# A change to a kernel

A Trainium2 kernel in raw Bass for eight cores. Each change is traced through the code before it is run; then its result is given, and at the end why.

## The inputs

From the reference program:

~~~python
kernel_name = 'mk_recurrent_d1_jaxref_1024_50e3e6'
def setup_inputs(seed: int = 0):
    np.random.seed(seed)
    _w = jnp.asarray
    def _L0_attn_setup():
        import jax, jax.numpy as jnp
        import numpy as np
        N_HEADS = 8
        HEAD_DIM = 128
        D_MODEL = N_HEADS * HEAD_DIM
        B, T = (4, 4096)
        FORGET_LB = 0.9
        RMS_EPS = 1e-06
        def _rmsnorm(x, w):
            var = jnp.mean(x * x, axis=-1, keepdims=True)
            return x * jax.lax.rsqrt(var + RMS_EPS) * w
        key = jax.random.key(seed)
        ks = jax.random.split(key, 4)
        x = jax.random.normal(ks[0], (B, T, D_MODEL), dtype=jnp.float32)
        norm_w = jnp.ones((D_MODEL,), dtype=jnp.float32)
        w_forget = jax.random.normal(ks[1], (D_MODEL, D_MODEL), dtype=jnp.float32) * 0.02
        w_input = jax.random.normal(ks[2], (D_MODEL, D_MODEL), dtype=jnp.float32) * 0.02
        w_output = jax.random.normal(ks[3], (D_MODEL, D_MODEL), dtype=jnp.float32) * 0.02
        return {'x': x, 'norm_w': norm_w, 'w_forget': w_forget, 'w_input': w_input, 'w_output': w_output}
    _L0_attn_in = _L0_attn_setup()
    def _L0_ffn_setup():
        import jax, jax.numpy as jnp
        import numpy as np
        H = 1024
        I = 4096
        E = 4
        LN_EPS = 1e-12
        def _layer_norm(x, gamma, beta, eps=LN_EPS):
            mu = jnp.mean(x, axis=-1, keepdims=True)
            var = jnp.mean(jnp.square(x - mu), axis=-1, keepdims=True)
            return (x - mu) * jax.lax.rsqrt(var + eps) * gamma + beta
        key = jax.random.key(seed)
        ks = jax.random.split(key, 8)
        B, S = (4, 512)
        scale = 0.02
        return {'hidden_states': jax.random.normal(ks[0], (B, S, H), jnp.float32), 'W_router': jax.random.normal(ks[1], (H, E), jnp.float32) * scale, 'W1': jax.random.normal(ks[2], (E, H, I), jnp.float32) * scale, 'b1': jax.random.normal(ks[3], (E, I), jnp.float32) * scale, 'Wo': jax.random.normal(ks[4], (I, H), jnp.float32) * scale, 'bo': jax.random.normal(ks[5], (H,), jnp.float32) * scale, 'ln_gamma': jnp.ones((H,), jnp.float32), 'ln_beta': jnp.zeros((H,), jnp.float32)}
    _L0_ffn_in = _L0_ffn_setup()
    _d = {
        "L0_attn_x": _L0_attn_in["x"],
        "L0_attn_norm_w": _L0_attn_in["norm_w"],
        "L0_attn_w_forget": _L0_attn_in["w_forget"],
        "L0_attn_w_input": _L0_attn_in["w_input"],
        "L0_attn_w_output": _L0_attn_in["w_output"],
        "L0_ffn_W_router": _L0_ffn_in["W_router"],
        "L0_ffn_W1": _L0_ffn_in["W1"],
        "L0_ffn_b1": _L0_ffn_in["b1"],
        "L0_ffn_Wo": _L0_ffn_in["Wo"],
        "L0_ffn_bo": _L0_ffn_in["bo"],
        "L0_ffn_ln_gamma": _L0_ffn_in["ln_gamma"],
        "L0_ffn_ln_beta": _L0_ffn_in["ln_beta"],
    }
    _x0 = _d["L0_attn_x"]
    _d["L0_attn_x"] = jax.random.normal(jax.random.fold_in(jax.random.key(seed), 1), (16, 2048, 1024), dtype=_x0.dtype)
    del _x0
    return _d
~~~

## The kernel

This version passes the check below. Parts that the changes do not touch are left out, as marked.

~~~python
import contextlib
import numpy as np
import concourse.bass as bass
import concourse.mybir as mybir
from concourse.bass_utils import run_bass_kernel_spmd
F32 = mybir.dt.float32
BF16 = mybir.dt.bfloat16
I32 = mybir.dt.int32
AF = mybir.ActivationFunctionType
OP = mybir.AluOpType
AX = mybir.AxisListType
D = 1024
KC = 8
T = 4096
TT = 512
NT = 8
SUB = 4
NB = 32
I_FF = 4096
IC = 32
E = 4
SL = 8
CH = 4
SW = 384
NSLOT = (T + E * (SW - 1)) // SW
SB = SW // 128
NBK = SB * NSLOT
NR = 3
ROW = T + SW
ES = CH * 128
# ... lines 31 to 33 left out
FORGET_LB = 0.9
ROUND = 12582912.0
XG = 12
KB = 1024
OFF_C, OFF_W1, OFF_XT, OFF_ST, OFF_LO = 17 * KB, 31 * KB, 95 * KB, 179 * KB, 206 * KB
W1BANKS = [0, 1, 2, 7, 3, 4]
FC = 3
NWB = len(W1BANKS)
BEGIN = ["T0", "R0", "C", "F", "W", "V0", "O"]
SUMS_FROM = {2: 3, 3: 11, 4: 16, 5: 23, 6: 28, 7: 35}
PE_AT = {q: [] for q in range(NT * KC)}
SUMS_AT = {1: [(1, 0), (1, 1)], 2: [(1, 2), (1, 3)]}
STAT_AT, ROOT_AT, XR_AT, XN_AT = {2: 1}, {3: 1}, {3: [(1, 0)], 4: [(1, 1)]}, {6: (1, 0), 7: (1, 1)}
PE_AT[5] += [("T", 1, 0), ("T", 1, 1)]
PE_AT[6] += [("T", 1, 2), ("T", 1, 3), ("T", 1, 4)]
PE_AT[7] += [("T", 1, 5), ("T", 1, 6), ("T", 1, 7)]
PE_AT[9].append(("R", 1))
for _t, _q in SUMS_FROM.items():
    for _i in range(4):
        SUMS_AT.setdefault(_q + _i, []).append((_t, _i))
        PE_AT[_q + 7 + _i] += [("T", _t, 2 * _i), ("T", _t, 2 * _i + 1)]
    STAT_AT[_q + 3], ROOT_AT[_q + 4] = _t, _t
# ... lines 56 to 59 left out
    PE_AT[8 * _t - 1].append(("V", _t))
PE_AT[50].append(("S", 1))
PE_AT[57].append(("S", 2))
PE_AT[62].append(("S", 3))
SORT_AT = {48: 1, 51: 2, 52: 3, 53: 4, 54: 5, 55: 6, 58: 7, 59: 8, 63: 9}
def counts():
    tr, vl = {}, {}
    for step in BEGIN:
        if step[0] == "T":
            for k in range(KC):
                tr["T", int(step[1]), k] = len(tr)
        elif step[0] in "RV":
            vl[step[0], int(step[1])] = len(vl)
    for q in range(NT * KC):
        if q >= KC:
            tr["Y", q // KC - 1, q % KC] = len(tr)
        for what in PE_AT[q]:
            if what[0] == "T":
                tr[what] = len(tr)
            else:
                vl[what] = len(vl)
    for b in range(NBK):
        if b == 2 * SB:
            for i in range(KC):
                tr["Y", NT - 1, i] = len(tr)
        for i in range(2):
            tr["G", b, i] = len(tr)
    return tr, vl
def build_core():
    nc = bass.Bass("TRN2", target_bir_lowering=False)
    xin = nc.dram_tensor("x", [T, D], F32, kind="ExternalInput").ap()
    wf = nc.dram_tensor("wf", [D, D], F32, kind="ExternalInput").ap()
    wiw = nc.dram_tensor("wiw", [D, D], F32, kind="ExternalInput").ap()
    wow = nc.dram_tensor("wow", [D, D], F32, kind="ExternalInput").ap()
    norw = nc.dram_tensor("norw", [D], F32, kind="ExternalInput").ap()
    wr = nc.dram_tensor("wr", [D, E], F32, kind="ExternalInput").ap()
    w1 = nc.dram_tensor("w1", [E, D, I_FF], F32, kind="ExternalInput").ap()
    b1 = nc.dram_tensor("b1", [E, I_FF], F32, kind="ExternalInput").ap()
    wo = nc.dram_tensor("wo", [I_FF, D], F32, kind="ExternalInput").ap()
    bo = nc.dram_tensor("bo", [D], F32, kind="ExternalInput").ap()
    gam = nc.dram_tensor("gam", [D], F32, kind="ExternalInput").ap()
    bet = nc.dram_tensor("bet", [D], F32, kind="ExternalInput").ap()
    out = nc.dram_tensor("out", [T, D], F32, kind="ExternalOutput").ap()
    xnr = nc.dram_tensor("xnr", [T, D], BF16, kind="Internal").ap()
    ysr = nc.dram_tensor("ysr", [T, D], BF16, kind="Internal").ap()
    inter = nc.dram_tensor("inter", [NT, 128, IC, TT], BF16, kind="Internal").ap()
    at_ = {"c": OFF_C}
    def place(name, shape, dt, off):
        return nc.alloc_sbuf_tensor_at(name, shape, dt, offset=off)
    def cst(name, shape, dt):
        size = int(np.prod(shape[1:])) * (2 if dt == BF16 else 4)
        off = at_["c"]
        at_["c"] = off + (size + 31) // 32 * 32
        assert at_["c"] <= OFF_W1
        return place(name, shape, dt, off)
# ... lines 115 to 126 left out
    norw_cm = cst("norw_cm", [128, KC], F32)
# ... lines 128 to 148 left out
    wfT = place("wfT", [128, KC * D], BF16, OFF_XT)
    woT = place("woT", [128, KC * D], BF16, OFF_XT + 16 * KB)
    xrT = [place("xrT%d" % i, [128, KC * TT], BF16, OFF_XT + 32 * KB + 8 * KB * i) for i in range(4)]
    wi_nat = place("wi_nat", [128, KC * D], BF16, OFF_XT + 48 * KB)
    r_slot = place("r_slot", [128, NB * 2 * NBK], BF16, OFF_XT + 64 * KB)
    r_unit = place("r_unit", [128, NB * 2 * NB], BF16, OFF_XT + 70 * KB)
    f_sb = [place("f_sb%d" % i, [128, TT], F32, OFF_ST + 2 * KB * i) for i in range(4)]
    o_sb = [place("o_sb%d" % i, [128, TT], F32, OFF_ST + 8 * KB + 2 * KB * i) for i in range(4)]
    u_sb = [place("u_sb%d" % i, [128, TT], F32, OFF_ST + 16 * KB + 2 * KB * i) for i in range(2)]
    s_sb = [place("s_sb%d" % i, [128, TT], F32, OFF_ST + 20 * KB + 2 * KB * i) for i in range(2)]
    wow_nat = place("wow_nat", [128, KC * D], BF16, OFF_ST)
    ytm = [place("ytm%d" % h, [128, SUB * TT], BF16, OFF_XT + 74 * KB + 4 * KB * h) for h in range(2)]
    hidx = place("hidx", [128, KC * 128], F32, OFF_ST + 16 * KB)
    wf_nat = place("wf_nat", [128, KC * D], BF16, OFF_LO)
    work = place("work", [128, 512], F32, OFF_ST + 24 * KB)
    bias_step = place("bias_step", [128, NSLOT * IC], F32, OFF_XT + 82 * KB)
    yfm = [place("yfm0", [128, KC * TT], BF16, OFF_LO), place("yfm1", [128, KC * TT], BF16, OFF_LO + 8 * KB)]
# ... lines 166 to 183 left out
    with es:
        bank = [es.enter_context(nc.psum_tensor("bank%d" % i, [128, TT], F32)) for i in range(8)]
        pj = bank[0:3]
        vb = bank[3:5]
        tr = [bank[5].bitcast(BF16), bank[6].bitcast(BF16)]
        wt = [bank[i].bitcast(BF16) for i in range(3)]
        vl = bank[7]
        def sem(name):
            return es.enter_context(nc.semaphore(name))
        d_x = [sem("d_x0"), sem("d_x1")]
        d_wr, d_wi = sem("d_wr"), sem("d_wi")
        d_wf, d_wo = [sem("d_wf0"), sem("d_wf1")], [sem("d_wo0"), sem("d_wo1")]
# ... lines 196 to 205 left out
        v_cst, v_norm, v_y, v_wv = sem("v_cst"), sem("v_norm"), sem("v_y"), sem("v_wv")
# ... lines 207 to 210 left out
        a_acc, a_root, a_g, a_rms = sem("a_acc"), sem("a_root"), sem("a_g"), sem("a_rms")
        tr_R, tr_F = [sem("tr_R0"), sem("tr_R1")], [sem("tr_F0"), sem("tr_F1")]
        vl_R, vl_F = sem("vl_R"), sem("vl_F")
        pj_R, pj_F = [sem("pj_R%d" % i) for i in range(3)], [sem("pj_F%d" % i) for i in range(3)]
        vb_R, vb_F = [sem("vb_R0"), sem("vb_R1")], [sem("vb_F0"), sem("vb_F1")]
        cs_R, wv_R = sem("cs_R"), sem("wv_R")
        wt_R, wt_F = [sem("wt_R%d" % i) for i in range(3)], [sem("wt_F%d" % i) for i in range(3)]
        w_R, w_F = [sem("w_R%d" % i) for i in range(NWB)], [sem("w_F%d" % i) for i in range(NWB)]
        u_R = sem("u_R")
        TR, VL = counts()
        def nth(n, of):
            return n // of + 1
        def g_of(s, ch, j):
            if s == 0 and ch < FC:
                return FC * j + ch
            return (s * CH + ch) * NSLOT + j
        NG1 = SL * CH * NSLOT
        def stored(r, rows):
            return 16 * len(range(r, rows, NR))
        with nc.Block() as block:
            @block.sync
            def _(sy):
                def load_x(t):
                    if t >= 2:
                        sy.wait_ge(v_norm, t - 1)
                    sy.dma_start(
                        out=x_buf[t % 2][:, :].rearrange("p (s d) -> p s d", s=SUB),
                        in_=xin[t * TT:(t + 1) * TT, :].rearrange("(s p) d -> p s d", p=128),
                    ).then_inc(d_x[t % 2], 16)
                def store_xn(t):
                    sy.wait_ge(v_norm, t + 1)
                    sy.dma_start(
                        out=xnr[t * TT:(t + 1) * TT, :].rearrange("(s p) d -> p s d", p=128),
                        in_=xn[:, :].rearrange("p (s d) -> p s d", s=SUB),
                    ).then_inc(d_xn, 16)
                def store_y(t, h):
                    for i in (4 * h + 2, 4 * h + 3):
                        n = TR["Y", t, i]
                        sy.wait_ge(tr_F[n % 2], nth(n, 2))
                    sy.dma_start(
                        out=ysr[t * TT:(t + 1) * TT, h * TT:(h + 1) * TT].rearrange("(s p) d -> p s d", p=128),
                        in_=ytm[h][:, :].rearrange("p (s d) -> p s d", s=SUB),
                    ).then_inc(d_y[h], 16)
                load_x(0)
                sy.dma_start(out=b1nat[:, :], in_=b1[:, :].rearrange("e (c p) -> (e c) p", p=128)).then_inc(d_cst, 16)
                sy.dma_start(out=nornat[:, :], in_=norw[:].rearrange("(k p) -> k p", p=128)).then_inc(d_cst, 16)
                store_xn(0)
                sy.wait_ge(d_wo[0], 16)
                load_x(1)
                sy.wait_ge(d_wo[1], 16)
                load_x(2)
                for q in range(NT * KC):
                    if q in XN_AT and XN_AT[q][1] == 1:
                        t = XN_AT[q][0]
                        store_xn(t)
                        if t + 2 < NT:
# ... lines 267 to 274 left out
                for c in range(IC):
                    last = g_of(c // CH, c % CH, NSLOT - 1)
                    sy.wait_ge(w_F[last % NWB], nth(last, NWB))
                    sy.dma_start(
                        out=inter[:, :, c, :].rearrange("t p n -> p t n"),
# ... lines 280 to 297 left out
                for t in range(1, NT):
                    for h in range(2):
                        if t >= 2:
                            sy.wait_ge(u_R, 4 * (t - 1))
                        sy.dma_start(out=it[t % 2][h][:, :], in_=inter[t, :, 16 * h:16 * h + 16, :]).then_inc(d_it[t % 2][h], 16)
                sy.wait_ge(d_out[0], 16 * (NB // 2))
                sy.wait_ge(d_out[1], 16 * (NB // 2))
            @block.gpsimd
            def _(g):
# ... lines 307 to 313 left out
                g.drain().then_inc(g_prep, 1)
                g.dma_start(out=wr_bf[:, :].rearrange("p (k e) -> p k e", k=KC),
                            in_=wr[:, :].rearrange("(k p) e -> p k e", p=128)).then_inc(d_wr, 16)
                for h in range(2):
                    g.dma_start(out=wf_nat[:, h * 4 * D:(h + 1) * 4 * D].rearrange("p (j k) -> p j k", j=4),
                                in_=wf[h * TT:(h + 1) * TT, :].rearrange("(j p) k -> p j k", p=128)).then_inc(d_wf[h], 16)
                g.dma_start(out=wi_nat[:, :].rearrange("p (j k) -> p j k", j=KC),
                            in_=wiw[:, :].rearrange("(j p) k -> p j k", p=128)).then_inc(d_wi, 16)
                for h in range(2):
                    g.dma_start(out=wow_nat[:, h * 4 * D:(h + 1) * 4 * D].rearrange("p (j k) -> p j k", j=4),
                                in_=wow[h * TT:(h + 1) * TT, :].rearrange("(j p) k -> p j k", p=128)).then_inc(d_wo[h], 16)
                def fmax(n):
                    gf = 2 * n
                    g.wait_ge(pj_F[gf % 3], nth(gf, 3))
                    g.tensor_scalar(f_sb[n % 4][:, :], f_sb[n % 4][:, :], 2.0, FORGET_LB, OP.min, OP.max).then_inc(g_fmax, 1)
                def gather(b):
                    if b == 0:
                        g.wait_ge(v_idx, 1)
                        g.wait_ge(d_xn, 16 * NT)
                    if b >= XG:
                        last = TR["G", b - XG, 1]
                        g.wait_ge(tr_R[last % 2], nth(last, 2))
                    g.indirect_dma_start(
                        out=xg[b % XG][:, :], out_offset=None, in_=xnr[:, :],
                        in_offset=bass.IndirectOffsetOnAxis(ap=idx_s[:, b:b + 1], axis=0),
                    ).then_inc(d_g[b % XG], 16)
                def load_rows(s, k):
                    g.dma_start(
                        out=w1k[s % 2][k][:, :].rearrange("p (e i) -> p e i", e=E),
                        in_=w1[:, k * 128:(k + 1) * 128, s * ES:(s + 1) * ES].rearrange("e p i -> p e i"),
                    ).then_inc(d_w1[s % 2], 16)
                def load_w1(s):
                    for k in range(KC):
                        load_rows(s, k)
# ... lines 348 to 393 left out
                def scatter(n):
                    g.wait_ge(v_o, n + 1)
                    g.indirect_dma_start(out=out[:, :], out_offset=bass.IndirectOffsetOnAxis(ap=idx_u[:, n:n + 1], axis=0),
                                         in_=zv[n % 2][:, :], in_offset=None).then_inc(d_out[n % 2], 16)
                for h in range(2):
                    g.wait_ge(d_y[h], 16 * NT)
                for n in range(3):
                    gather_unit(n)
# ... lines 402 to 413 left out
                g.wait_ge(d_out[1], 16 * (NB // 2))
            @block.tensor
            def _(te):
                def fill_tr(n):
                    if n >= 2:
                        te.wait_ge(tr_F[n % 2], n // 2)
                def emptied_tr(last):
                    te.wait_ge(tr_F[last % 2], nth(last, 2))
                    te.wait_ge(tr_F[(last - 1) % 2], nth(last - 1, 2))
                def fill_vl(step):
                    if VL[step] >= 1:
                        te.wait_ge(vl_F, VL[step])
                def do_T(t, k):
                    n = TR["T", t, k]
                    te.wait_ge(v_xr, t + 1)
                    fill_tr(n)
                    for sub in range(SUB):
                        ins = te.transpose(tr[n % 2][:, sub * 128:(sub + 1) * 128],
                                           xr[t % 2][:, sub * D + k * 128:sub * D + (k + 1) * 128], ident_bf[:, :])
                    ins.then_inc(tr_R[n % 2], 1)
                def do_R(t):
                    emptied_tr(TR["T", t, KC - 1])
                    if t == 0:
                        te.wait_ge(d_wr, 16)
                    fill_vl(("R", t))
                    for sub in range(SUB):
                        for k in range(KC):
                            ins = te.matmul(vl[:, sub * E:(sub + 1) * E],
                                            xrT[t % 4][:, k * TT + sub * 128:k * TT + (sub + 1) * 128],
                                            wr_bf[:, k * E:(k + 1) * E], start=(k == 0), stop=(k == KC - 1))
                    ins.then_inc(vl_R, 1)
                def do_wT(step, nat, landed):
                    for h in range(2):
                        te.wait_ge(landed[h], 16)
                        for k in range(KC):
                            n = (16 if step == "O" else 0) + KC * h + k
                            if n >= 3:
                                te.wait_ge(wt_F[n % 3], n // 3)
                            for i in range(4):
                                j = 4 * h + i
                                ins = te.transpose(wt[n % 3][:, i * 128:(i + 1) * 128],
                                                   nat[:, j * D + k * 128:j * D + (k + 1) * 128], ident_bf[:, :])
                            ins.then_inc(wt_R[n % 3], 1)
                def do_C():
                    te.wait_ge(d_cst, 32)
                    te.transpose(vb[0][:, 0:128], b1nat[:, :], ident_f[:, :])
                    te.transpose(vb[0][:, 128:128 + KC], nornat[:, :], ident_f[0:KC, 0:KC]).then_inc(cs_R, 1)
                def do_W():
                    te.wait_ge(d_wi, 16)
                    for k in range(KC):
                        for h in range(KC):
                            ins = te.matmul(vb[1][:, k * KC + h:k * KC + h + 1],
                                            wi_nat[:, h * D + k * 128:h * D + (k + 1) * 128], ones_bf[:, 0:1],
                                            start=True, stop=True)
                    ins.then_inc(wv_R, 1)
                def do_V(t):
                    fill_vl(("V", t))
                    if t == 0:
                        te.wait_ge(v_wv, 1)
                    else:
                        emptied_tr(TR["T", t, KC - 1])
                    for k in range(KC):
                        ins = te.matmul(vl[:, :], wvp[:, k * 128:(k + 1) * 128], xrT[t % 4][:, k * TT:(k + 1) * TT],
                                        start=(k == 0), stop=(k == KC - 1))
                    ins.then_inc(vl_R, 1)
                def do_Y(t, i):
                    h, sub = i // 4, i % 4
                    te.wait_ge(v_y, KC * t + 4 * (h + 1))
                    n = TR["Y", t, i]
                    fill_tr(n)
                    for j in range(4):
                        c = 4 * h + j
                        ins = te.transpose(tr[n % 2][:, j * 128:(j + 1) * 128],
                                           yfm[t % 2][:, c * TT + sub * 128:c * TT + (sub + 1) * 128], ident_bf[:, :])
                    ins.then_inc(tr_R[n % 2], 1)
                def do_S(i):
                    fill_vl(("S", i))
# ... lines 491 to 494 left out
                    else:
                        te.wait_ge(v_pos, i - 1)
                        of, nh = (r_slot, NBK) if i == 2 else (r_unit, NB)
                        for b in range(NB):
                            ins = te.matmul(vl[:, 0:2 * nh], oh_lo[:, b * 128:(b + 1) * 128],
                                            of[:, b * 2 * nh:(b + 1) * 2 * nh], start=(b == 0), stop=(b == NB - 1))
                    ins.then_inc(vl_R, 1)
                def do_chunk(q):
                    t, c = q // KC, q % KC
                    for which, wT in ((0, wfT), (1, woT)):
                        g_ = 2 * q + which
                        if g_ >= 3:
                            te.wait_ge(pj_F[g_ % 3], g_ // 3)
                        for k in range(KC):
                            ins = te.matmul(pj[g_ % 3][:, :], wT[:, k * D + c * 128:k * D + (c + 1) * 128],
                                            xrT[t % 4][:, k * TT:(k + 1) * TT], start=(k == 0), stop=(k == KC - 1))
                        ins.then_inc(pj_R[g_ % 3], 1)
                    if c == 0:
                        te.wait_ge(vl_F, VL["V", t] + 1)
                    if q >= 2:
                        te.wait_ge(vb_F[q % 2], q // 2)
                    te.matmul(vb[q % 2][:, :], sel_bf[:, c * 128:(c + 1) * 128], vs_bf[t % 2][:, :],
                              start=True, stop=True).then_inc(vb_R[q % 2], 1)
                    if t > 0:
                        do_Y(t - 1, c)
                    for what in PE_AT[q]:
                        if what[0] == "T":
                            do_T(what[1], what[2])
                        elif what[0] == "R":
                            do_R(what[1])
                        elif what[0] == "V":
                            do_V(what[1])
                        else:
                            do_S(what[1])
                te.wait_ge(v_cst, 1)
                for k in range(KC):
                    do_T(0, k)
                do_R(0)
                do_C()
                do_wT("F", wf_nat, d_wf)
                do_W()
                do_V(0)
                do_wT("O", wow_nat, d_wo)
                for n in range(29, 32):
                    te.wait_ge(wt_F[n % 3], nth(n, 3))
                er = []
                for q in range(NT * KC):
                    do_chunk(q)
                    if q >= 57:
                        for j in range(2 * (q - 57), 2 * (q - 57) + 2):
                            r = te.alloc_register("expert%d" % j)
                            te.reg_load(r, eoff_i[0:1, j:j + 1])
                            er.append(r)
                def do_G(j, h):
                    b = SB * j + h
                    te.wait_ge(d_g[b % XG], 16 * (b // XG + 1))
                    for kq in range(2):
                        n = TR["G", b, kq]
                        fill_tr(n)
                        for q in range(4):
                            k = 4 * kq + q
                            ins = te.transpose(tr[n % 2][:, q * 128:(q + 1) * 128],
                                               xg[b % XG][:, k * 128:(k + 1) * 128], ident_bf[:, :])
                        ins.then_inc(tr_R[n % 2], 1)
                for i in range(3):
                    last = 2 * KC * NT - 1 - i
                    te.wait_ge(pj_F[last % 3], nth(last, 3))
                te.wait_ge(vl_F, len(VL))
                def first(s, ch, j):
                    n = g_of(s, ch, j)
                    if n >= NWB:
                        te.wait_ge(w_F[n % NWB], n // NWB)
                    elif n >= 4:
                        te.wait_ge(vb_F[n - 4], NT * KC // 2)
                    v = bass.RuntimeValue.of_register_unchecked(
                        er[j], min_val=0, max_val=3 * ES, guaranteed_mod_val=0, out_of_modulus=1 << s)
                    held = []
                    if ch > 0:
                        v = v + ch * 128
                        held.append(te.to_reg(v))
                    held.append(te.to_reg(v * 2))
                    for k in range(KC):
                        ins = te.matmul(bank[W1BANKS[n % NWB]][:, 0:SW], w1k[s % 2][k][:, bass.ds(v, 128)],
                                        xT[:, (j * KC + k) * SW:(j * KC + k + 1) * SW],
                                        start=(k == 0), stop=(k == KC - 1))
                        te.free_register(bass.RegisterHandle(name=ins.ins.ins[1].regref, engine=te.engine))
                    ins.then_inc(w_R[n % NWB], 1)
                    for r in held:
                        te.free_register(r)
# ... lines 584 to 605 left out
                def second(u, c, half, b):
                    return te.matmul(bank[2 * (u % 4) + half][:, :],
                                     it[b][c // 16][:, (c % 16) * TT + (u % 4) * 128:(c % 16) * TT + (u % 4) * 128 + 128],
                                     wo_sb[c // 16][:, (c % 16) * D + half * TT:(c % 16) * D + (half + 1) * TT],
                                     start=(c == 0), stop=(c == IC - 1))
# ... lines 611 to 649 left out
            def _(sc):
# ... lines 651 to 664 left out
                def root(t):
                    sc.wait_ge(v_var, t + 1)
                    sc.activation(stt[t % 2][:, 20:28], stt[t % 2][:, 20:28], AF.Sqrt).then_inc(a_root, 1)
                def ev_T(t, k):
                    n = TR["T", t, k]
                    sc.wait_ge(tr_R[n % 2], nth(n, 2))
                    sc.copy(xrT[t % 4][:, k * TT:(k + 1) * TT], tr[n % 2][:, 0:TT]).then_inc(tr_F[n % 2], 1)
                def ev_wT(step, dst):
                    for i in range(1, 16, 2):
                        n = i + (16 if step == "O" else 0)
                        h, k = i // KC, i % KC
                        sc.wait_ge(wt_R[n % 3], nth(n, 3))
                        sc.activation(dst[:, k * D + h * TT:k * D + (h + 1) * TT], wt[n % 3][:, 0:TT], AF.Identity,
                                      scale=norw_cm[:, k:k + 1]).then_inc(wt_F[n % 3], 1)
                def ev_R(t):
                    sc.wait_ge(vl_R, VL["R", t] + 1)
                    sc.copy(lg_all[:, t * SUB * E:(t + 1) * SUB * E], vl[:, 0:SUB * E]).then_inc(vl_F, 1)
                def ev_V(t):
                    sc.wait_ge(vl_R, VL["V", t] + 1)
                    sc.copy(vs_bf[t % 2][:, :], vl[:, :]).then_inc(vl_F, 1)
                def ev_Y(t, i):
                    h, sub = i // 4, i % 4
                    if t > 0 and sub == 0:
                        sc.wait_ge(d_y[h], 16 * t)
                    n = TR["Y", t, i]
                    sc.wait_ge(tr_R[n % 2], nth(n, 2))
                    sc.copy(ytm[h][:, sub * TT:(sub + 1) * TT], tr[n % 2][:, 0:TT]).then_inc(tr_F[n % 2], 1)
                def do_chunk(q):
                    for which, dst in ((0, f_sb), (1, o_sb)):
                        g_ = 2 * q + which
                        sc.wait_ge(pj_R[g_ % 3], nth(g_, 3))
                        if q >= 4 and which == 0:
                            sc.wait_ge(v_y, q - 3)
                        sc.activation(dst[q % 4][:, :], pj[g_ % 3][:, :], AF.Sigmoid).then_inc(pj_F[g_ % 3], 1)
                    if q >= KC:
                        ev_Y(q // KC - 1, q % KC)
                    for what in PE_AT[q]:
                        if what[0] == "T":
                            ev_T(what[1], what[2])
                        elif what[0] == "R":
                            ev_R(what[1])
                        elif what[0] == "V":
                            ev_V(what[1])
                    for tile_part in SUMS_AT.get(q, []):
                        sums(*tile_part)
                    if q in ROOT_AT:
                        root(ROOT_AT[q])
                for part in range(4):
                    sums(0, part)
                root(0)
                for k in range(KC):
                    ev_T(0, k)
                ev_R(0)
                sc.wait_ge(v_cm, 1)
                ev_wT("F", wfT)
                ev_V(0)
                ev_wT("O", woT)
                for q in range(NT * KC):
                    do_chunk(q)
                def ev_G(j, h, half):
                    n = TR["G", SB * j + h, half]
                    if j == 12 and h == 0:
                        for i in range(2):
                            sc.wait_ge(d_y[i], 16 * NT)
                    sc.wait_ge(tr_R[n % 2], nth(n, 2))
                    sc.copy(xT[:, j * KC * SW:(j + 1) * KC * SW].rearrange("p (k n) -> p k n", k=KC)
                            [:, 4 * half:4 * half + 4, h * 128:(h + 1) * 128],
                            tr[n % 2][:, 0:TT].rearrange("p (k n) -> p k n", k=4)).then_inc(tr_F[n % 2], 1)
                for h in range(SB):
                    for half in range(2):
# ... lines 735 to 754 left out
            def _(v):
                def stat(t):
                    q = stt[t % 2]
                    v.wait_ge(a_acc, t + 1)
                    v.tensor_scalar(q[:, 8:12], q[:, 0:4], 1.0 / D, None, OP.mult)
                    v.drain()
                    v.scalar_tensor_tensor(q[:, 12:16], q[:, 8:12], -1.0, q[:, 8:12], OP.mult, OP.mult)
                    v.drain()
                    v.scalar_tensor_tensor(q[:, 16:20], q[:, 4:8], 1.0 / D, q[:, 12:16], OP.mult, OP.add)
                    v.drain()
                    v.tensor_scalar(q[:, 20:24], q[:, 16:20], EPS1, None, OP.add)
                    v.tensor_scalar(q[:, 24:28], q[:, 16:20], 1.0 + EPS2, EPS1 * EPS2, OP.mult, OP.add)
                    v.drain().then_inc(v_var, 1)
                def make_xr(t, half):
                    q = stt[t % 2]
                    if half == 0:
                        v.wait_ge(a_root, t + 1)
                        v.reciprocal(q[:, 20:28], q[:, 20:28])
                        v.drain()
                        if t >= 2:
                            for k in (KC - 2, KC - 1):
                                last = TR["T", t - 2, k]
                                v.wait_ge(tr_R[last % 2], nth(last, 2))
                    for sub in (2 * half, 2 * half + 1):
                        v.tensor_scalar(xr[t % 2][:, sub * D:(sub + 1) * D], x_buf[t % 2][:, sub * D:(sub + 1) * D],
                                        q[:, 8 + sub:9 + sub], q[:, 24 + sub:25 + sub], OP.subtract, OP.mult)
                    if half == 1:
                        v.drain().then_inc(v_xr, 1)
                def make_xn(t, half):
                    q = stt[t % 2]
                    if t >= 1 and half == 0:
                        v.wait_ge(d_xn, 16 * t)
                    for sub in (2 * half, 2 * half + 1):
                        v.tensor_scalar(xn[:, sub * D:(sub + 1) * D], x_buf[t % 2][:, sub * D:(sub + 1) * D],
                                        q[:, 8 + sub:9 + sub], q[:, 20 + sub:21 + sub], OP.subtract, OP.mult)
                    if half == 1:
                        v.drain().then_inc(v_norm, 1)
                def ev_wT(step, dst):
                    for i in range(0, 16, 2):
                        n = i + (16 if step == "O" else 0)
                        h, k = i // KC, i % KC
                        v.wait_ge(wt_R[n % 3], nth(n, 3))
                        v.tensor_scalar(dst[:, k * D + h * TT:k * D + (h + 1) * TT], wt[n % 3][:, 0:TT],
                                        norw_cm[:, k:k + 1], None, OP.mult).then_inc(wt_F[n % 3], 1)
                def do_chunk(n):
                    t, c = n // KC, n % KC
                    go = 2 * n + 1
                    v.wait_ge(vb_R[n % 2], nth(n, 2))
                    v.wait_ge(g_fmax, n + 1)
                    v.scalar_tensor_tensor(u_sb[n % 2][:, :], f_sb[n % 4][:, :], 1.0, vb[n % 2][:, :],
                                           OP.subtract, OP.mult).then_inc(vb_F[n % 2], 1)
                    v.drain()
                    v.tensor_tensor_scan(s_sb[n % 2][:, :], f_sb[n % 4][:, :], u_sb[n % 2][:, :],
                                         0.0 if t % 4 == 0 else carry[:, c:c + 1], OP.mult, OP.add)
                    v.drain()
                    v.wait_ge(pj_F[go % 3], nth(go, 3))
                    if t >= 2 and c == 0:
                        for i in (KC - 2, KC - 1):
                            last = TR["Y", t - 2, i]
                            v.wait_ge(tr_R[last % 2], nth(last, 2))
                    v.tensor_copy(carry[:, c:c + 1], s_sb[n % 2][:, TT - 1:TT])
                    v.tensor_tensor(yfm[t % 2][:, c * TT:(c + 1) * TT], o_sb[n % 4][:, :], s_sb[n % 2][:, :],
                                    OP.mult).then_inc(v_y, 1)
                    if n in STAT_AT:
                        stat(STAT_AT[n])
                    for tile_half in XR_AT.get(n, []):
                        make_xr(*tile_half)
                    if n in XN_AT:
                        make_xn(*XN_AT[n])
                    if n in SORT_AT:
                        sort_part[SORT_AT[n]]()
# ... lines 826 to 930 left out
                def places():
                    v.tensor_tensor(oh_lo[:, :].rearrange("p (b m) -> p b m", b=NB),
                                    iota_bf[:, :].rearrange("p (o m) -> p o m", o=1).broadcast_to([128, NB, 128]),
                                    lo_bf.rearrange("p (b o) -> p b o", o=1).broadcast_to([128, NB, 128]), OP.is_equal)
                    v.drain()
# ... lines 936 to 946 left out
                def ids(dst, nh):
                    v.tensor_copy(pre[:, 0:nh], vl[:, nh:2 * nh])
                    v.drain()
                    v.scalar_tensor_tensor(dst, vl[:, 0:nh], 128.0, pre[:, 0:nh], OP.mult, OP.add)
                    v.drain().then_inc(vl_F, 1)
                def sort5():
                    digits(spos)
                    places()
                def sort6():
                    blocks(r_slot, NBK)
                def sort7():
                    v.wait_ge(vl_R, VL["S", 2] + 1)
                    ids(idx_s[:, :], NBK)
                    v.drain().then_inc(v_idx, 1)
                    digits(pos)
                    places()
                def sort8():
                    blocks(r_unit, NB)
# ... lines 965 to 986 left out
                v.tensor_scalar(tri_bf[:, :], iota_f[:, :], pidx[:, :], None, OP.is_gt)
                v.tensor_scalar(sel_bf[:, :], hidx[:, :], pidx[:, :], -1.0, OP.is_equal, OP.mult)
                v.drain().then_inc(v_cst, 1)
                stat(0)
                for half in range(2):
                    make_xr(0, half)
                for half in range(2):
                    make_xn(0, half)
                v.wait_ge(cs_R, 1)
                v.tensor_copy(b1cm[:, :], vb[0][:, 0:128])
                v.tensor_copy(norw_cm[:, :], vb[0][:, 128:128 + KC])
                v.drain().then_inc(v_cm, 1)
                ev_wT("F", wfT)
                v.wait_ge(wv_R, 1)
                v.tensor_tensor(wvp[:, :].rearrange("p (k m) -> p k m", k=KC)[:, :, 0:KC],
                                vb[1][:, 0:KC * KC].rearrange("p (k h) -> p k h", k=KC),
                                norw_cm[:, :].rearrange("p (k o) -> p k o", o=1).broadcast_to([128, KC, KC]), OP.mult)
                v.drain().then_inc(v_wv, 1)
                ev_wT("O", woT)
                for n in range(NT * KC):
                    do_chunk(n)
                for b in range(SB, NBK):
                    n, j, h = TR["G", b, 0], b // SB, b % SB
                    if b == 12 * SB:
                        for i in range(2):
                            v.wait_ge(d_y[i], 16 * NT)
                    v.wait_ge(tr_R[n % 2], nth(n, 2))
                    v.tensor_copy(xT[:, j * KC * SW:(j + 1) * KC * SW].rearrange("p (k n) -> p k n", k=KC)
                                  [:, 0:4, h * 128:(h + 1) * 128],
                                  tr[n % 2][:, 0:TT].rearrange("p (k n) -> p k n", k=4)).then_inc(tr_F[n % 2], 1)
                for r in range(NR):
                    v.wait_ge(d_st[r], stored(r, IC))
# ... lines 1019 to 1060 left out
_NC_CACHE = {}
# ... lines 1062 to 1091 left out
~~~

## The check

Each version is built for the chip and then run in the instruction-level simulator with its race detector on. The run must end, and the outputs must be finite and agree with the reference within bounds. A version can fail by a data race, a semaphore race, a deadlock, NaN or inf, wrong values, a read of memory that it has not written, or a refusal by the build. The simulator fills memory that was never written with NaN and refuses most reads of bytes that still belong to an earlier tile.

## Change 1, to the kernel above

~~~diff
--- before.py
+++ after.py
@@ -39,14 +39,13 @@
 W1BANKS = [0, 1, 2, 7, 3, 4]
 FC = 3
 NWB = len(W1BANKS)
-BEGIN = ["T0", "R0", "C", "F", "W", "V0", "O"]
-SUMS_FROM = {2: 3, 3: 11, 4: 16, 5: 23, 6: 28, 7: 35}
+EARLY = 4
+SUMS_FROM = {2: 5, 3: 11, 4: 16, 5: 23, 6: 28, 7: 35}
 PE_AT = {q: [] for q in range(NT * KC)}
-SUMS_AT = {1: [(1, 0), (1, 1)], 2: [(1, 2), (1, 3)]}
-STAT_AT, ROOT_AT, XR_AT, XN_AT = {2: 1}, {3: 1}, {3: [(1, 0)], 4: [(1, 1)]}, {6: (1, 0), 7: (1, 1)}
-PE_AT[5] += [("T", 1, 0), ("T", 1, 1)]
-PE_AT[6] += [("T", 1, 2), ("T", 1, 3), ("T", 1, 4)]
-PE_AT[7] += [("T", 1, 5), ("T", 1, 6), ("T", 1, 7)]
+SUMS_AT = {3: [(1, 0), (1, 1)], 4: [(1, 2), (1, 3)]}
+STAT_AT, ROOT_AT, XR_AT, XN_AT = {2: 1}, {5: 1}, {3: [(1, 0)], 4: [(1, 1)]}, {6: (1, 0), 7: (1, 1)}
+PE_AT[6] += [("T", 1, 0), ("T", 1, 1), ("T", 1, 2)]
+PE_AT[7] += [("T", 1, 3), ("T", 1, 4), ("T", 1, 5), ("T", 1, 6), ("T", 1, 7)]
 PE_AT[9].append(("R", 1))
 for _t, _q in SUMS_FROM.items():
     for _i in range(4):
@@ -63,13 +62,17 @@
 PE_AT[62].append(("S", 3))
 SORT_AT = {48: 1, 51: 2, 52: 3, 53: 4, 54: 5, 55: 6, 58: 7, 59: 8, 63: 9}
 def counts():
-    tr, vl = {}, {}
-    for step in BEGIN:
-        if step[0] == "T":
-            for k in range(KC):
-                tr["T", int(step[1]), k] = len(tr)
-        elif step[0] in "RV":
-            vl[step[0], int(step[1])] = len(vl)
+    tr, vl, pjn = {}, {("R", 0): 0, ("V", 0): 1}, {}
+    for k in range(KC):
+        tr["T", 0, k] = len(tr)
+    for step, which in (("F", "f"), ("O", "o")):
+        for i in range(16):
+            pjn[step, i] = len(pjn)
+        for q in range(EARLY):
+            pjn[which, q] = len(pjn)
+    for q in range(EARLY, NT * KC):
+        pjn["f", q] = len(pjn)
+        pjn["o", q] = len(pjn)
     for q in range(NT * KC):
         if q >= KC:
             tr["Y", q // KC - 1, q % KC] = len(tr)
@@ -84,7 +87,7 @@
                 tr["Y", NT - 1, i] = len(tr)
         for i in range(2):
             tr["G", b, i] = len(tr)
-    return tr, vl
+    return tr, vl, pjn
 def build_core():
     nc = bass.Bass("TRN2", target_bir_lowering=False)
     xin = nc.dram_tensor("x", [T, D], F32, kind="ExternalInput").ap()
@@ -214,10 +217,9 @@
         pj_R, pj_F = [sem("pj_R%d" % i) for i in range(3)], [sem("pj_F%d" % i) for i in range(3)]
         vb_R, vb_F = [sem("vb_R0"), sem("vb_R1")], [sem("vb_F0"), sem("vb_F1")]
         cs_R, wv_R = sem("cs_R"), sem("wv_R")
-        wt_R, wt_F = [sem("wt_R%d" % i) for i in range(3)], [sem("wt_F%d" % i) for i in range(3)]
         w_R, w_F = [sem("w_R%d" % i) for i in range(NWB)], [sem("w_F%d" % i) for i in range(NWB)]
         u_R = sem("u_R")
-        TR, VL = counts()
+        TR, VL, PJ = counts()
         def nth(n, of):
             return n // of + 1
         def g_of(s, ch, j):
@@ -255,9 +257,8 @@
                 sy.dma_start(out=b1nat[:, :], in_=b1[:, :].rearrange("e (c p) -> (e c) p", p=128)).then_inc(d_cst, 16)
                 sy.dma_start(out=nornat[:, :], in_=norw[:].rearrange("(k p) -> k p", p=128)).then_inc(d_cst, 16)
                 store_xn(0)
-                sy.wait_ge(d_wo[0], 16)
+                sy.wait_ge(d_wi, 16)
                 load_x(1)
-                sy.wait_ge(d_wo[1], 16)
                 load_x(2)
                 for q in range(NT * KC):
                     if q in XN_AT and XN_AT[q][1] == 1:
@@ -317,13 +318,13 @@
                 for h in range(2):
                     g.dma_start(out=wf_nat[:, h * 4 * D:(h + 1) * 4 * D].rearrange("p (j k) -> p j k", j=4),
                                 in_=wf[h * TT:(h + 1) * TT, :].rearrange("(j p) k -> p j k", p=128)).then_inc(d_wf[h], 16)
-                g.dma_start(out=wi_nat[:, :].rearrange("p (j k) -> p j k", j=KC),
-                            in_=wiw[:, :].rearrange("(j p) k -> p j k", p=128)).then_inc(d_wi, 16)
                 for h in range(2):
                     g.dma_start(out=wow_nat[:, h * 4 * D:(h + 1) * 4 * D].rearrange("p (j k) -> p j k", j=4),
                                 in_=wow[h * TT:(h + 1) * TT, :].rearrange("(j p) k -> p j k", p=128)).then_inc(d_wo[h], 16)
+                g.dma_start(out=wi_nat[:, :].rearrange("p (j k) -> p j k", j=KC),
+                            in_=wiw[:, :].rearrange("(j p) k -> p j k", p=128)).then_inc(d_wi, 16)
                 def fmax(n):
-                    gf = 2 * n
+                    gf = PJ["f", n]
                     g.wait_ge(pj_F[gf % 3], nth(gf, 3))
                     g.tensor_scalar(f_sb[n % 4][:, :], f_sb[n % 4][:, :], 2.0, FORGET_LB, OP.min, OP.max).then_inc(g_fmax, 1)
                 def gather(b):
@@ -417,6 +418,9 @@
                 def fill_tr(n):
                     if n >= 2:
                         te.wait_ge(tr_F[n % 2], n // 2)
+                def fill_pj(n):
+                    if n >= 3:
+                        te.wait_ge(pj_F[n % 3], n // 3)
                 def emptied_tr(last):
                     te.wait_ge(tr_F[last % 2], nth(last, 2))
                     te.wait_ge(tr_F[(last - 1) % 2], nth(last - 1, 2))
@@ -446,14 +450,13 @@
                     for h in range(2):
                         te.wait_ge(landed[h], 16)
                         for k in range(KC):
-                            n = (16 if step == "O" else 0) + KC * h + k
-                            if n >= 3:
-                                te.wait_ge(wt_F[n % 3], n // 3)
+                            n = PJ[step, KC * h + k]
+                            fill_pj(n)
                             for i in range(4):
                                 j = 4 * h + i
                                 ins = te.transpose(wt[n % 3][:, i * 128:(i + 1) * 128],
                                                    nat[:, j * D + k * 128:j * D + (k + 1) * 128], ident_bf[:, :])
-                            ins.then_inc(wt_R[n % 3], 1)
+                            ins.then_inc(pj_R[n % 3], 1)
                 def do_C():
                     te.wait_ge(d_cst, 32)
                     te.transpose(vb[0][:, 0:128], b1nat[:, :], ident_f[:, :])
@@ -499,22 +502,24 @@
                             ins = te.matmul(vl[:, 0:2 * nh], oh_lo[:, b * 128:(b + 1) * 128],
                                             of[:, b * 2 * nh:(b + 1) * 2 * nh], start=(b == 0), stop=(b == NB - 1))
                     ins.then_inc(vl_R, 1)
-                def do_chunk(q):
+                def proj(q, which, wT):
                     t, c = q // KC, q % KC
-                    for which, wT in ((0, wfT), (1, woT)):
-                        g_ = 2 * q + which
-                        if g_ >= 3:
-                            te.wait_ge(pj_F[g_ % 3], g_ // 3)
-                        for k in range(KC):
-                            ins = te.matmul(pj[g_ % 3][:, :], wT[:, k * D + c * 128:k * D + (c + 1) * 128],
-                                            xrT[t % 4][:, k * TT:(k + 1) * TT], start=(k == 0), stop=(k == KC - 1))
-                        ins.then_inc(pj_R[g_ % 3], 1)
+                    n = PJ[which, q]
+                    fill_pj(n)
+                    for k in range(KC):
+                        ins = te.matmul(pj[n % 3][:, :], wT[:, k * D + c * 128:k * D + (c + 1) * 128],
+                                        xrT[t % 4][:, k * TT:(k + 1) * TT], start=(k == 0), stop=(k == KC - 1))
+                    ins.then_inc(pj_R[n % 3], 1)
+                def heads(q):
+                    t, c = q // KC, q % KC
                     if c == 0:
                         te.wait_ge(vl_F, VL["V", t] + 1)
                     if q >= 2:
                         te.wait_ge(vb_F[q % 2], q // 2)
                     te.matmul(vb[q % 2][:, :], sel_bf[:, c * 128:(c + 1) * 128], vs_bf[t % 2][:, :],
                               start=True, stop=True).then_inc(vb_R[q % 2], 1)
+                def others(q):
+                    t, c = q // KC, q % KC
                     if t > 0:
                         do_Y(t - 1, c)
                     for what in PE_AT[q]:
@@ -532,14 +537,27 @@
                 do_R(0)
                 do_C()
                 do_wT("F", wf_nat, d_wf)
+                for i in range(13, 16):
+                    te.wait_ge(pj_F[PJ["F", i] % 3], nth(PJ["F", i], 3))
+                for q in range(EARLY):
+                    proj(q, "f", wfT)
+                do_wT("O", wow_nat, d_wo)
+                for i in range(13, 16):
+                    te.wait_ge(pj_F[PJ["O", i] % 3], nth(PJ["O", i], 3))
+                for q in range(EARLY):
+                    proj(q, "o", woT)
                 do_W()
                 do_V(0)
-                do_wT("O", wow_nat, d_wo)
-                for n in range(29, 32):
-                    te.wait_ge(wt_F[n % 3], nth(n, 3))
+                for q in range(EARLY - 1):
+                    heads(q)
                 er = []
-                for q in range(NT * KC):
-                    do_chunk(q)
+                for q in range(EARLY, NT * KC):
+                    proj(q, "f", wfT)
+                    proj(q, "o", woT)
+                    if q == EARLY:
+                        heads(EARLY - 1)
+                    heads(q)
+                    others(q)
                     if q >= 57:
                         for j in range(2 * (q - 57), 2 * (q - 57) + 2):
                             r = te.alloc_register("expert%d" % j)
@@ -557,7 +575,7 @@
                                                xg[b % XG][:, k * 128:(k + 1) * 128], ident_bf[:, :])
                         ins.then_inc(tr_R[n % 2], 1)
                 for i in range(3):
-                    last = 2 * KC * NT - 1 - i
+                    last = len(PJ) - 1 - i
                     te.wait_ge(pj_F[last % 3], nth(last, 3))
                 te.wait_ge(vl_F, len(VL))
                 def first(s, ch, j):
@@ -671,11 +689,11 @@
                     sc.copy(xrT[t % 4][:, k * TT:(k + 1) * TT], tr[n % 2][:, 0:TT]).then_inc(tr_F[n % 2], 1)
                 def ev_wT(step, dst):
                     for i in range(1, 16, 2):
-                        n = i + (16 if step == "O" else 0)
+                        n = PJ[step, i]
                         h, k = i // KC, i % KC
-                        sc.wait_ge(wt_R[n % 3], nth(n, 3))
+                        sc.wait_ge(pj_R[n % 3], nth(n, 3))
                         sc.activation(dst[:, k * D + h * TT:k * D + (h + 1) * TT], wt[n % 3][:, 0:TT], AF.Identity,
-                                      scale=norw_cm[:, k:k + 1]).then_inc(wt_F[n % 3], 1)
+                                      scale=norw_cm[:, k:k + 1]).then_inc(pj_F[n % 3], 1)
                 def ev_R(t):
                     sc.wait_ge(vl_R, VL["R", t] + 1)
                     sc.copy(lg_all[:, t * SUB * E:(t + 1) * SUB * E], vl[:, 0:SUB * E]).then_inc(vl_F, 1)
@@ -689,13 +707,13 @@
                     n = TR["Y", t, i]
                     sc.wait_ge(tr_R[n % 2], nth(n, 2))
                     sc.copy(ytm[h][:, sub * TT:(sub + 1) * TT], tr[n % 2][:, 0:TT]).then_inc(tr_F[n % 2], 1)
-                def do_chunk(q):
-                    for which, dst in ((0, f_sb), (1, o_sb)):
-                        g_ = 2 * q + which
-                        sc.wait_ge(pj_R[g_ % 3], nth(g_, 3))
-                        if q >= 4 and which == 0:
-                            sc.wait_ge(v_y, q - 3)
-                        sc.activation(dst[q % 4][:, :], pj[g_ % 3][:, :], AF.Sigmoid).then_inc(pj_F[g_ % 3], 1)
+                def gate(q, which, dst):
+                    n = PJ[which, q]
+                    sc.wait_ge(pj_R[n % 3], nth(n, 3))
+                    if q >= 4 and which == "f":
+                        sc.wait_ge(v_y, q - 3)
+                    sc.activation(dst[q % 4][:, :], pj[n % 3][:, :], AF.Sigmoid).then_inc(pj_F[n % 3], 1)
+                def others(q):
                     if q >= KC:
                         ev_Y(q // KC - 1, q % KC)
                     for what in PE_AT[q]:
@@ -717,10 +735,17 @@
                 ev_R(0)
                 sc.wait_ge(v_cm, 1)
                 ev_wT("F", wfT)
+                for q in range(EARLY):
+                    gate(q, "f", f_sb)
+                ev_wT("O", woT)
+                for q in range(EARLY):
+                    gate(q, "o", o_sb)
                 ev_V(0)
-                ev_wT("O", woT)
                 for q in range(NT * KC):
-                    do_chunk(q)
+                    if q >= EARLY:
+                        gate(q, "f", f_sb)
+                        gate(q, "o", o_sb)
+                    others(q)
                 def ev_G(j, h, half):
                     n = TR["G", SB * j + h, half]
                     if j == 12 and h == 0:
@@ -791,14 +816,14 @@
                         v.drain().then_inc(v_norm, 1)
                 def ev_wT(step, dst):
                     for i in range(0, 16, 2):
-                        n = i + (16 if step == "O" else 0)
+                        n = PJ[step, i]
                         h, k = i // KC, i % KC
-                        v.wait_ge(wt_R[n % 3], nth(n, 3))
+                        v.wait_ge(pj_R[n % 3], nth(n, 3))
                         v.tensor_scalar(dst[:, k * D + h * TT:k * D + (h + 1) * TT], wt[n % 3][:, 0:TT],
-                                        norw_cm[:, k:k + 1], None, OP.mult).then_inc(wt_F[n % 3], 1)
+                                        norw_cm[:, k:k + 1], None, OP.mult).then_inc(pj_F[n % 3], 1)
                 def do_chunk(n):
                     t, c = n // KC, n % KC
-                    go = 2 * n + 1
+                    go = PJ["o", n]
                     v.wait_ge(vb_R[n % 2], nth(n, 2))
                     v.wait_ge(g_fmax, n + 1)
                     v.scalar_tensor_tensor(u_sb[n % 2][:, :], f_sb[n % 4][:, :], 1.0, vb[n % 2][:, :],
@@ -990,19 +1015,19 @@
                 stat(0)
                 for half in range(2):
                     make_xr(0, half)
-                for half in range(2):
-                    make_xn(0, half)
                 v.wait_ge(cs_R, 1)
                 v.tensor_copy(b1cm[:, :], vb[0][:, 0:128])
                 v.tensor_copy(norw_cm[:, :], vb[0][:, 128:128 + KC])
                 v.drain().then_inc(v_cm, 1)
                 ev_wT("F", wfT)
+                for half in range(2):
+                    make_xn(0, half)
+                ev_wT("O", woT)
                 v.wait_ge(wv_R, 1)
                 v.tensor_tensor(wvp[:, :].rearrange("p (k m) -> p k m", k=KC)[:, :, 0:KC],
                                 vb[1][:, 0:KC * KC].rearrange("p (k h) -> p k h", k=KC),
                                 norw_cm[:, :].rearrange("p (k o) -> p k o", o=1).broadcast_to([128, KC, KC]), OP.mult)
                 v.drain().then_inc(v_wv, 1)
-                ev_wT("O", woT)
                 for n in range(NT * KC):
                     do_chunk(n)
                 for b in range(SB, NBK):
~~~

### Trace

1. The hunks in order.
 - Schedule: `BEGIN` goes and `EARLY = 4` arrives. `SUMS_FROM[2]` moves from 3 to 5, `SUMS_AT` for tile 1 to 3 and 4, `ROOT_AT` for tile 1 to 5, and the tile 1 transposes to q = 6 and 7.
 - `counts()`: a third table `pjn` numbers the fills of banks 0 to 2.
 - Semaphores: `wt_R`, `wt_F` go; `pj_R`, `pj_F` take over.
 - Sync queue: `load_x(1)` now waits `d_wi`; the waits on `d_wo` go.
 - Pool queue: the `wow` loads move ahead of the `wi` load; `fmax` takes its index from `PJ`.
 - TensorE: `fill_pj`, `proj`, `heads` and `others`; four f projections precede the "O" transposes, four o projections follow them; W and V come later.
 - ScalarE: `gate` and `others`; four f gates come between `ev_wT("F")` and `ev_wT("O")`, four o gates after the latter.
 - VectorE: `PJ` numbering; `make_xn(0)` moves after `ev_wT("F")`; the wvp step moves after `ev_wT("O")`.

2. Numbering. F takes 0..15, f0..f3 take 16..19, O takes 20..35, o0..o3 take 36..39, and f4 = 40, o4 = 41, up to 40 + 2·60 − 1 = 159. TensorE fills in that order: F, f early, O, o early, then f and o alternately. Bank is n % 3, and `pj` and `wt` are both banks 0 to 2. `fill_pj(20)` waits `pj_F[2]` ≥ 6, met by the emptying of 2, 5, 8, 11, 14, 17. Those six include f1 = 17, so the count names the right consumer. `len(PJ) - 1 - i` gives 159, 158, 157, the last three fills.

3. Can two consumers of one bank increment `pj_F` out of order? For consecutive fills on bank 0, 0 is VectorE's and 3 is ScalarE's. Fill 3 waits `pj_F[0]` ≥ 1 before TensorE signals it, so ScalarE cannot increment earlier. One fill at a time per bank is outstanding, which closes the mixed-incrementer question.

4. PSUM elsewhere. `do_C` fills bank 3 and VectorE copies it before `v_cm`. `do_W` fills bank 4 and is read before `v_wv`. `do_V(0)` waits `v_wv` ≥ 1, and `heads(0)` waits `vl_F` ≥ 2, later than both. `heads(2)` waits `vb_F[0]` ≥ 1 from VectorE chunk 0. Bank 7 carries V0 after R0 through `fill_vl`. These are ordered.

5. Does the new schedule stall forever? VectorE after chunk 2 runs `stat(1)`, which waits `a_acc` ≥ 2. The sums of tile 1 end in ScalarE `others(4)`. Before that, ScalarE needs f4 (`v_y` ≥ 1, met by chunk 0) and o4. TensorE reaches `proj(4)` after `heads(2)`, which needs chunk 0 only. So the sums run. The body of `sums` is left out.
 `make_xr(1, 0)` after chunk 3 waits `a_root` ≥ 2 from `others(5)`. The gate for f5 needs `v_y` ≥ 2, and TensorE passes `heads(4)` with `vb_F[0]` ≥ 2 from chunk 2. `do_T(1, 0)` at q = 6 waits `v_xr` ≥ 2, set after chunk 4; `heads(6)` needs that chunk anyway. No cycle appears.

6. Tile loads. `load_x(2)` waits `v_norm` ≥ 1, set by `make_xn(0, 1)`, now after `ev_wT("F")`. That evacuation needs the `v_cm` work, TensorE and ScalarE's half of the F evacuations. `store_xn(0)` waits the same count. `wi_nat` at `OFF_XT + 48 KB` shares bytes with `xrT[2]` and `xrT[3]`. Tile 2's transposes start at q = 5 + 7 = 12, long after `do_W`, whose reads precede `wv_R`, `v_wv` and V0 in the chain. That overlap stays ordered.

7. Other overlaps of the early gates. Destinations are `f_sb[0..3]` and `o_sb[0..3]`. Placement: `f_sb%d` at `OFF_ST + 2 * KB * i` covers OFF_ST + 0 to 8 KB. `o_sb%d` at `OFF_ST + 8 * KB + 2 * KB * i` covers 8 to 16 KB. `wow_nat = place("wow_nat", [128, KC * D], BF16, OFF_ST)` is 8·1024·2 = 16 KB, covering 0 to 16 KB. No hunk moves any of them. So `f_sb[i]` is exactly the 2 KB of row block j = i of `wow_nat`, and the whole f set is its half h = 0.

8. Was this overlap closed in the old order? Formerly ScalarE ran `ev_wT("O", woT)` before its first sigmoid, and TensorE waited for fills 29, 30 and 31 before the first projection. Every read of `wow_nat` had ended before a gate wrote. The new order puts `gate(q, "f", f_sb)` for q = 0..3 before `ev_wT("O", woT)`.

9. What does the early gate wait for? For q = 0: n = 16, `sc.wait_ge(pj_R[1], 6)`; the `v_y` wait applies only to q ≥ 4. `pj_R[1]` reaches 6 when TensorE ends `proj(0, "f", wfT)`. Before it TensorE waited `d_wf[0]`, `d_wf[1]`, `d_cst`, `d_wr` and the F evacuations. `te.wait_ge(landed[h], 16)` on `d_wo[0]` comes only inside `do_wT("O", ...)`, after the four f projections. No wait on `d_wo` remains on ScalarE, and the sync queue's waits on it have gone.

10. Could the DMA queue itself order the two writes? The `wow` load is issued on Pool after `wf`, but the Trainium skill's DMA page says that completions are not ordered between DMAs and that only the full semaphore count means landed. The arrival of `wf` says nothing about `wow`. So the DMA write of `wow_nat` half 0 and the sigmoid write of `f_sb[0]` touch the same 2 KB with nothing ordering them.

11. The reader side, with numbers. TensorE's O fill 20 reads `nat[:, j * D : j * D + 128]` for j = 0..3, the first 256 bytes of each of `f_sb[0..3]`. Its `fill_pj(20)` demands that f1 (fill 17) has been gated, and ScalarE gates f0 before f1. So blocks j = 0 and 1 have been the target of sigmoid writes before the first O transpose. Gates f2 (fill 18) and f3 (fill 19) are not awaited by fill 20: fill 21 waits for 18 and fill 22 for 19. Fill 20 therefore reads blocks 2 and 3 unordered with those gate writes. Pool's `fmax` rewrites the same bytes once `pj_F` passes; its call sites are left out and are not needed here.

12. Does half 1 suffer too? `o_sb` overlaps j = 4..7. The o gates follow the o projections, which follow the waits on O fills 13..15, so every O transpose has finished. That half is ordered; the f half alone fails.

13. If no detector stopped the run, the f gates and the `wow` load would contend. Whichever lands last, the transposes could read fp32 sigmoid bytes as bf16 weights, giving a wrong `woT` or unusual bit patterns. That is a consequence of the same overlap and comes later.

14. Weighing. Bank numbering, PSUM order and progress all close. The unordered accesses between the early f gates and `wow_nat` (DMA write against ScalarE write, and TensorE read against ScalarE write) exist on every schedule, because no semaphore chain joins them, and they are met during start-up. The forecast is a data race at OFF_ST, between `f_sb` and `wow_nat`, ahead of any wrong output.

Verdict before the run: it fails with a data race (chance of passing: 3 in 100).

### Result

The version failed with a data race.

~~~text
RaceCondition: Single-core race (core 0)
WRITE(f_sb0_101) without proper synchronization with prior op WRITE(wow_nat_113) that updates d_wo0 to 16, but this WRITE only waited on d_wo0 >= 0. The prior op is SDMA packets on SWDGE queue 0 (qPoolDynamic) engines 0,1,2,3,4,5,6,7,8,9,10,11,12,13,14,15 (#3 on engine 0).
Prior Instruction I-373 :  PL DMACopy out=[dt.bfloat16@wow_nat_113_set:[[8192, 128], [1024, 4], [1, 1024]]] in=[dt.float32@wow_set:[[1024, 128], [131072, 4], [1, 1024]]] queue=qPoolDynamic mode=Copy oob_is_err=True cce_op=AluOpType.bypass single_packet=False ant_dge_precooked=False  update:S[d_wo0]+=16
Current Instruction I-19329 : ACT Activation out=[dt.float32@f_sb0_101_set:[[512, 128], [1, 512]]] in=[dt.float32@bank1_set:[[512, 128], [1, 512]], 0, 1, 0] func=ActivationFunctionType.Sigmoid  update:S[pj_F1]++1
~~~

## Trying a fix

Steps 7 to 10 already found this fault: Activation I-19329 writes `f_sb0` after f0's projection in bank 1, while DMA I-373 may still fill `wow_nat`. A repair needs bytes no early gate writes. `wow_nat` can take `wi_nat`'s old place; `wi_nat` fits over `wf_nat` after the F transposes.

~~~diff
--- before.py
+++ after.py
@@ -153,5 +153,5 @@
     woT = place("woT", [128, KC * D], BF16, OFF_XT + 16 * KB)
     xrT = [place("xrT%d" % i, [128, KC * TT], BF16, OFF_XT + 32 * KB + 8 * KB * i) for i in range(4)]
-    wi_nat = place("wi_nat", [128, KC * D], BF16, OFF_XT + 48 * KB)
+    wi_nat = place("wi_nat", [128, KC * D], BF16, OFF_LO)
     r_slot = place("r_slot", [128, NB * 2 * NBK], BF16, OFF_XT + 64 * KB)
     r_unit = place("r_unit", [128, NB * 2 * NB], BF16, OFF_XT + 70 * KB)
@@ -160,5 +160,5 @@
     u_sb = [place("u_sb%d" % i, [128, TT], F32, OFF_ST + 16 * KB + 2 * KB * i) for i in range(2)]
     s_sb = [place("s_sb%d" % i, [128, TT], F32, OFF_ST + 20 * KB + 2 * KB * i) for i in range(2)]
-    wow_nat = place("wow_nat", [128, KC * D], BF16, OFF_ST)
+    wow_nat = place("wow_nat", [128, KC * D], BF16, OFF_XT + 48 * KB)
     ytm = [place("ytm%d" % h, [128, SUB * TT], BF16, OFF_XT + 74 * KB + 4 * KB * h) for h in range(2)]
     hidx = place("hidx", [128, KC * 128], F32, OFF_ST + 16 * KB)
@@ -322,4 +322,5 @@
                     g.dma_start(out=wow_nat[:, h * 4 * D:(h + 1) * 4 * D].rearrange("p (j k) -> p j k", j=4),
                                 in_=wow[h * TT:(h + 1) * TT, :].rearrange("(j p) k -> p j k", p=128)).then_inc(d_wo[h], 16)
+                g.wait_ge(pj_R[PJ["F", 15] % 3], nth(PJ["F", 15], 3))
                 g.dma_start(out=wi_nat[:, :].rearrange("p (j k) -> p j k", j=KC),
                             in_=wiw[:, :].rearrange("(j p) k -> p j k", p=128)).then_inc(d_wi, 16)
~~~

No gate shares bytes with `wow_nat` now; `xrT[2]` is written only after the O transposes. Pool's wait for `pj_R[0]` >= 6 puts the `wi` load behind every read of `wf_nat`, and VectorE's wait for `wv_R` puts `yfm` writes behind `do_W`. The wait needs only loads issued before it, so no cycle forms. `wi_nat` ends at 222 KB, as `wf_nat` does. Left-out placements or a fault hidden behind the first are the remaining risk. Chance of passing: 86 in 100.

The patched version passed the check.

The run confirms that the moved buffers, with Pool's wait, pass the check; by the code, moving `wow_nat` ends the reported race, and the wait guards the new overlap of `wi_nat` with `wf_nat`. The patched version was not run on a chip. Neither was tested alone. The patch cures the fault, and in return the `wi` load, with `load_x(1)` and `load_x(2)` behind it, waits for the F transposes. "The wait needs only loads issued before it" is too narrow: the F transposes also need `x`, `b1` and `norw` from the sync queue, where no wait precedes them, and the work of VectorE and ScalarE on these.

## Why change 1 failed

The deciding rule comes from the message and the code: a write must be ordered, directly or through a chain, behind the full landing of an earlier DMA into the same bytes; a wait for that DMA's full count gives this order, and here there was none. Before the change, the O evacuations preceded every sigmoid, and TensorE waited for fills 29 to 31 before the first projection.

Values would be wrong on a chip as well (inferred, not run): fill 20 waits for gates f0 and f1, so either these overwrite the weights or the DMA overwrites the gates.

The trace in hindsight. The forecast of a data race was right, and steps 7 to 9 decided it. Step 13 goes too far with "Whichever lands last": where the load lands after a gate, it puts the weights back and the gate's values are lost, so the transposes meet gate values only where a gate, or Pool's `fmax`, writes after the load. The verdict does not rest on that step. Step 5 touched the left-out body of `sums`; the patched version keeps that schedule, so the result settles that it does not stall in the simulator. The second pair named, TensorE's O reads against the f gates, is absent from the patched version because `wow_nat` moved.

To carry over. When a change moves writes ahead of a load or its readers, list every buffer placed on the same bytes and check that the moved write waits, directly or through a chain, for that load's full count and for its last read, or that the load waits for the moved write and the last use of what it wrote.
